# A change to a kernel

A Trainium2 kernel in raw Bass. Each change is traced through the code before it is run; then its result is given, and at the end why.

## The inputs

The reference program's inputs, by name, type and shape:

~~~text
L0_attn_hidden_states: float32 [4, 1024, 256]
L0_attn_in_proj_w: float32 [256, 1024]
L0_attn_conv_w: float32 [512, 4]
L0_attn_conv_b: float32 [512]
L0_attn_x_proj_w: float32 [512, 96]
L0_attn_dt_proj_w: float32 [64, 512]
L0_attn_dt_bias: float32 [512]
L0_attn_A_log: float32 [512, 16]
L0_attn_D_param: float32 [512]
L0_attn_out_proj_w: float32 [512, 256]
L0_ffn_gate_w: float32 [8, 256]
L0_ffn_gate_b: float32 [8]
L0_ffn_w1: float32 [8, 256, 512]
L0_ffn_b1: float32 [8, 512]
L0_ffn_w2: float32 [8, 512, 256]
L0_ffn_b2: float32 [8, 256]
L1_attn_Wqa: float32 [256, 64]
L1_attn_Wqb: float32 [64, 256]
L1_attn_Wkva: float32 [256, 32]
L1_attn_Wkvb: float32 [32, 128]
L1_attn_Wout: float32 [256, 256]
L1_attn_bout: float32 [256]
L1_ffn_gate_w: float32 [256, 8]
L1_ffn_w1: float32 [8, 256, 1024]
L1_ffn_w2: float32 [8, 1024, 256]
~~~

## The kernel

This version passes the check below. Parts that the changes do not touch are left out, as marked.

~~~python
from contextlib import ExitStack
import numpy as np
import concourse.bass as bass
from concourse import mybir
F32 = mybir.dt.float32
BF16 = mybir.dt.bfloat16
I32 = mybir.dt.int32
ALU = mybir.AluOpType
ACT = mybir.ActivationFunctionType
AX = mybir.AxisListType.X
P = 128
BANK = 512
BATCH, SEQ, DM = 4, 1024, 256
TOK = BATCH * SEQ
NT = TOK // P
TPB = SEQ // P
KC = DM // P
# ... lines 18 to 22 left out
class Names:
    def __init__(self, nc, ctx, stage):
        self.nc, self.ctx, self.stage = nc, ctx, stage
    def sb(self, name, shape, dt=F32):
        return self.ctx.enter_context(self.nc.sbuf_tensor(f"{self.stage}_{name}", shape, dt))
    def sem(self, name):
        return self.nc.alloc_semaphore(name=f"{self.stage}_{name}")
class Loads:
    def __init__(self, n, name, pairs):
        self.loaded, self.pairs = n.sem(f"{name}_loaded"), pairs
        self.total = 16 * len(pairs)
    def start(self, sp):
        for dst, src in self.pairs:
# ... lines 36 to 42 left out
CH = 512
# ... lines 44 to 62 left out
    def __init__(self, n):
        self.dt, self.du = n.sb("dt0", [P, SEQ]), n.sb("du0", [P, SEQ])
        self.pick = n.sb("pick", [3 * NBC, len(SCAN_DVE), P], BF16)
        self.turn = n.sb("turn", [3 * NBC, NBC], BF16)
        self.bT = n.sb("bT", [P, TPB, len(SCAN_ACT)])
        self.duT = n.sb("duT", [P, TPB, P])
        self.pick_made, self.a_step = n.sem("pick_made"), n.sem("a_step")
        self.dt_in = n.sem("dt_in0")
        self.bT_psum, self.bT_made = n.sem("bT_psum"), n.sem("bT_made")
        self.duT_psum, self.duT_made = n.sem("duT_psum"), n.sem("duT_made")
def norm_front(nc, g, load_from, bc_parts, dram, weights, for_scan, early):
    with ExitStack() as ctx:
        n = Names(nc, ctx, "front")
        PS, X, ident = g["PS"], g["X"], g["ident"]
        w_in, w_x, w_dt, taps, cbias, w_in_loads, loads = weights
        rows_of, a_neg, _, _, scan_loads = for_scan
        HALVES = SEQ // BANK
        TC = CH // P
# ... lines 81 to 86 left out
        xnT = n.sb("xnT", [P, 2, KC, CH])
# ... lines 88 to 124 left out
        STEPS = range(NCH + 2)
# ... lines 126 to 378 left out
        def _(dve):
# ... lines 380 to 411 left out
            def convolve(q, m):
                h = q % HB
                acc = PS[:, CBANK, :]
                for tap in range(NTAP):
                    src = xpad[:, m, h * CH + tap:h * CH + tap + CH]
# ... lines 417 to 530 left out
def scan_weights(n, g):
# ... lines 532 to 534 left out
    w_out = n.sb("w_out", [P, MT, DM])
# ... lines 536 to 541 left out
CG = 4
GW = P // CG
class Rows:
    def __init__(self):
        self.by_act = list(range(0, 10)) + list(range(16, 20)) + list(range(24, 28))
        self.by_pool = list(range(10, 16)) + list(range(20, 24))
        self.by_dve = list(range(28, 32))
        self.groups = [(0, 16), (16, 24), (24, 32)]
        self.pairs_by_dve = (14, 15)
    def made(self, owner, pair):
        return sum(t < 2 * pair + 2 for t in owner)
    def copied(self, pair):
        return sum(p not in self.pairs_by_dve for p in range(pair + 1)), sum(p in self.pairs_by_dve for p in range(pair + 1))
def mamba_scan(nc, g, bc_parts, dram, weights, early, odd_rows, xn_rows, x_rows):
    with ExitStack() as ctx:
        n = Names(nc, ctx, "scan")
        PS, X, ident = g["PS"], g["X"], g["ident"]
        _, a_neg, d_par, w_out, _ = weights
# ... lines 560 to 562 left out
        NHC, NH = 4, 3
# ... lines 564 to 573 left out
        scaled = n.sb("scaled", [P, TPB, P])
# ... lines 575 to 585 left out
        YB, OB, TB = 4, 6, 7
# ... lines 587 to 596 left out
        TC = CH // P
# ... lines 598 to 628 left out
        def unit(b, m, s):
# ... lines 630 to 641 left out
        def _(sp):
# ... lines 643 to 655 left out
            def rows(r, b):
# ... lines 657 to 712 left out
        def _(pe):
# ... lines 714 to 834 left out
            def gate(r):
# ... lines 836 to 857 left out
        def _(act):
# ... lines 859 to 873 left out
            def scale(b, m, i, first):
                k = NA * (b * MT + m) + i
                if i == 0:
                    act.wait_ge(duT_made, HALVES * (b * MT + m + 1))
                for half in range(HALVES):
                    if not (first and i == 0):
                        act.wait_ge(act_bu, HALVES * (k - 1) + half + 1)
                    for t in range(half * TPB // HALVES, (half + 1) * TPB // HALVES):
                        op = act.activation(scaled[:, t, :], duT[:, t, :], ACT.Copy, scale=bT[:, t, i:i + 1])
                    op.then_inc(scaled_made, 1)
            def decay(b, m, s, first):
                if not (first and s < 2):
                    act.wait_ge(scanned, unit(b, m, s) - 1)
                to = dA[:, s % 2, :] if by_pool(s) is None else pair_of(s)
# ... lines 888 to 937 left out
        def _(dve):
# ... lines 939 to 975 left out
            def group(b, m, first, last, out):
                before = (b, m - 1) if m else (b - 1, MT - 1)
                for s in range(NST):
# ... lines 979 to 981 left out
                    step = out_step(m, s, out)
# ... lines 983 to 1095 left out
def gate_weights(n, gate, bias=None):
# ... lines 1097 to 1106 left out
ROW = DM + NE
# ... lines 1108 to 1115 left out
def route_consts(n, g):
# ... lines 1117 to 1120 left out
    own = n.sb("own", [P, 1])
# ... lines 1122 to 1125 left out
def route_top2(nc, g, ids, owner, xn_rows, consts, ahead):
    with ExitStack() as ctx:
        n = Names(nc, ctx, "route")
        PS = g["PS"]
        before_p, tile_no, tile_start, lanes, own, loads = consts
        order = g["order"]
# ... lines 1132 to 1160 left out
        STEPS = [(0, 8), (8, 16), (16, 24), (24, 28), (28, NT)]
        TC = CH // P
        WB, TB, IB = 3, 4, 2
# ... lines 1164 to 1195 left out
        def _(dve):
# ... lines 1197 to 1202 left out
            for r in range(NCH // CG):
                src = PS[:, r, :].rearrange("p (i j e) -> p j i e", i=TC, j=CG)[:, :, :, 0:NE]
                dst = probs[:, r * CG * TC:(r + 1) * CG * TC, :].rearrange("p (j i) e -> p j i e", j=CG)
# ... lines 1206 to 1290 left out
def experts_top2(nc, g, weights, ids, owner, xn_rows, sums):
    with ExitStack() as ctx:
        n = Names(nc, ctx, "ffn1")
        PS, ident = g["PS"], g["ident"]
# ... lines 1295 to 1310 left out
        XT, HB_, YB = 0, 2, 6
        HALF_HC = HC // 2
        def hidden(s, c):
# ... lines 1314 to 1445 left out
NH, NKV, HD = 16, 4, 16
QL, KVL = 64, 32
LOW = QL + KVL
GH = NH // NKV
NQK = NH + NKV
PARTS = 3
VW = 32
BIG = -1e30
# ... lines 1454 to 1466 left out
def norm_project(nc, g, load_from, v_all, heads, q_dram, k_dram, out_sem, weights, ahead):
    with ExitStack() as ctx:
        n = Names(nc, ctx, "proj")
        PS, X, ident = g["PS"], g["X"], g["ident"]
        TC = CH // P
# ... lines 1472 to 1479 left out
        xnT = n.sb("xnT", [P, 2, KC, CH])
# ... lines 1481 to 1498 left out
        LB, UB, TB, XB = 0, 1, 3, 6
# ... lines 1500 to 1504 left out
        def _(sp):
            src = load_from[0].rearrange("b (t p) c -> p (b t) c", p=P)
# ... lines 1507 to 1536 left out
        def _(pe):
# ... lines 1538 to 1563 left out
            def turn_heads(c):
                pe.wait_ge(roped, 2 * (c + 1))
                for blk in range(NB3):
                    rows = rows_of_block[blk]
# ... lines 1568 to 1589 left out
        def _(act):
# ... lines 1591 to 1604 left out
            def copy_up(c):
# ... lines 1606 to 1608 left out
                for i in range(TC):
                    act.wait_ge(up_psum, TC * c + i + 1)
                    bank = PS[:, UB + i % 2, :]
                    act.activation(qk[:, c % 2, i, :, :], bank[:, 0:NQK * HD].rearrange("p (h d) -> p h d", h=NQK),
                                   ACT.Copy).then_inc(up_copied, 1)
                    act.activation(v_all[:, c * TC + i, :, 0:HD], bank[:, NQK * HD:NQK * HD + NKV * HD]
                                   .rearrange("p (h d) -> p h d", h=NKV), ACT.Copy).then_inc(up_copied, 1)
            def first_part(c):
                if c >= 2:
                    act.wait_ge(out_sem[c % 2], 16 * NB3 * (c // 2))
                for blk in range(NB3):
                    rows = rows_of_block[blk]
                    act.wait_ge(t_psum, NB3 * c + blk + 1)
                    act.activation(parts[0:rows, c % 2, blk, 0, :], PS[0:rows, TB + blk, :], ACT.Copy).then_inc(part_act, 1)
            def second_part(c):
                for blk in range(NB3):
                    rows = rows_of_block[blk]
                    act.wait_ge(part_dve, 2 * NB3 * c + blk + 1)
                    act.activation(parts[0:rows, c % 2, blk, 1, :], rest[0:rows, blk, :], ACT.Copy).then_inc(part_act, 1)
# ... lines 1628 to 1652 left out
        def _(dve):
# ... lines 1654 to 1680 left out
            def chain_to_nmr(k):
# ... lines 1682 to 1685 left out
                dve.reciprocal(rstd[:, at], rstd[:, at]).then_inc(small, 1)
# ... lines 1687 to 1689 left out
            def last_parts(c, part):
                for blk in range(NB3):
                    rows = rows_of_block[blk]
                    dve.wait_ge(part_act, 2 * NB3 * c + (part - 1) * NB3 + blk + 1)
                    if part == 1 and c:
                        dve.wait_ge(part_dve, 2 * NB3 * (c - 1) + NB3 + blk + 1)
                    src = PS[0:rows, TB + blk, :] if part == 1 else rest[0:rows, blk, :]
                    dst = rest[0:rows, blk, :] if part == 1 else parts[0:rows, c % 2, blk, 2, :]
                    dve.tensor_tensor(dst, src, parts[0:rows, c % 2, blk, part - 1, :], ALU.subtract).then_inc(part_dve, 1)
            def by_cos(c):
# ... lines 1700 to 1704 left out
                dve.tensor_tensor(rq[:, s, :, :, :], qk[:, s, :, :, :],
                                  cos[:, s * TC:(s + 1) * TC, None, :].to_broadcast(full), ALU.mult).then_inc(cos_done, 1)
# ... lines 1707 to 1714 left out
            dve.memset(v_all[:, :, :, :], 0.0).then_inc(v_zero, 1)
            dve.wait_ge(v_zero, 1)
            dve.memset(v_all[:, :, :, HD:HD + 1], 1.0).then_inc(v_set, 1)
# ... lines 1718 to 1742 left out
        def _(pool):
# ... lines 1744 to 1767 left out
            pool.memset(heads[1][KR:KM, :, :], 1.0).then_inc(k_set, 1)
# ... lines 1769 to 1786 left out
KB = SEQ // P
NU = BATCH * NKV
STEPS = [(0, kb) for kb in range(KB // 2)] + [(1, kb) for kb in range(KB)]
NSTEP = len(STEPS)
PIECES = [
    [(0, 0, 0, 4, P), (1, 0, 0, 2, 2 * P), (1, 0, 2, 2, 2 * P)] + [(t, 0, j, 1, (t + 1) * P) for t in (2, 3) for j in range(GH)],
    [(4, 0, j, 1, BANK) for j in range(GH)] + [(4, 1, 0, 4, P)] +
# ... lines 1794 to 1828 stand in the diff
    return mask_f, bout, loads
def load_heads(sp, heads, q_dram, k_dram, w):
    Q, K, q_in = heads
    b, kv = divmod(w, NKV)
    for r in range(len(QPART)):
        rows = slice(r * HD, (r + 1) * HD)
        sp.dma_start(Q[rows, kv, :, :],
                     q_dram[QPART[r], kv * GH * HD:(kv + 1) * GH * HD, b * SEQ:(b + 1) * SEQ]
# ... lines 1837 to 1843 stand in the diff
        mask_f, bout, loads = weights
        mask = n.sb("mask", [P, P], BF16)
        ident_b = n.sb("ident_b", [P, P], BF16)
# ... lines 1847 to 1869 stand in the diff
        def cuts_through(w, x):
            return 2 * (w * KB + sum(on_diagonal(y) for y in range(x + 1)))
        def first_column(x):
            h, kb = STEPS[x]
            return max(0, kb * P - h * BANK)
        @block.sync
        def _(sp):
            def send_maxima(w, h):
                b, kv = divmod(w, NKV)
                sp.wait_ge(m_cut, 2 * w + h + 1)
                sp.dma_start(m_dram[b, kv, h, :, :].rearrange("n (r p) -> r n p", p=P), m_parts[:, :, :]).then_inc(m_out, 16)
                sp.wait_ge(m_out, 16 * (2 * w + h + 1))
                sp.dma_start(Q[KR:KM, kv, :, h * BANK:(h + 1) * BANK],
                             m_dram[b, kv, h, :, :].rearrange("n (j t) -> n j t", j=GH)).then_inc(m_in[kv], 16)
            send_maxima(0, 0)
            for out in out_sem:
                sp.wait_ge(out, 8 * 3 * NCH)
# ... lines 1887 to 1898 stand in the diff
            loads.wait(pool)
            for w in range(NU):
                for x in range(NSTEP):
                    if on_diagonal(x):
                        for pair in range(2):
                            pool.wait_ge(pt_made, 2 * (NSTEP * w + x) + pair + 1)
# ... lines 1905 to 1910 stand in the diff
        def _(pe):
            loads.wait(pe)
            pe.wait_ge(consts, 2)
            def maxima_scores(w, h, i, k):
                b, kv = divmod(w, NKV)
# ... lines 1916 to 1922 stand in the diff
                                   K[0:KR, kv, k0:k0 + width], start=True, stop=not diagonal, skip_group_check=True)
                    if diagonal:
                        mm = pe.matmul(PS[:, k % NSB, at + width - P:at + width], ident_b[:, :], mask[:, :],
                                       start=False, stop=True, skip_group_check=True)
                mm.then_inc(piece_made, 1)
            def turn_maxima(w, h, k):
                if h == 0:
                    pe.wait_ge(piece_read, order[maxima_of(w, 0)[-1]] + 1)
                else:
# ... lines 1932 to 1943 stand in the diff
                    if k >= NSB:
# ... lines 1945 to 1954 stand in the diff
                if kb == 0 and pair == 0:
                    pe.wait_ge(m_in[kv], 16 * (2 * b + h + 1))
                if num >= 2:
                    pe.wait_ge(pt_made, num - 1)
                lo = first_column(x)
                for z in range(2):
                    mm = pe.matmul(PS[:, ST + 2 * pair + z, 0:BANK - lo], K[:, kv, kb * P:(kb + 1) * P],
                                   Q[:, kv, 2 * pair + z, h * BANK + lo:(h + 1) * BANK],
                                   start=True, stop=True, skip_group_check=True)
                mm.then_inc(st_made, 1)
# ... lines 1965 to 1971 stand in the diff
                    pe.wait_ge(pt_made, 2 * (NSTEP * w + x + 1))
                lo = first_column(x)
                for j in range(GH):
                    mm = pe.matmul(PS[j * VW:(j + 1) * VW, OB, lo:BANK], v_all[:, b * KB + kb, kv, :],
                                   pt[:, (NSTEP * w + x) % 4, j, 0:BANK - lo],
                                   start=kb == 0, stop=kb == HK * (h + 1) - 1, skip_group_check=True)
                mm.then_inc(pv_done, 1)
            pieces(fill)
            for w in range(NU):
                for x in range(NSTEP):
# ... lines 1982 to 1984 left out
                    pieces(in_unit[w][x][1])
                    if x:
                        weigh_v(w, x - 1)
                    elif w:
# ... lines 1989 to 2002 stand in the diff
                    for pair in range(2):
                        act.wait_ge(st_made, 2 * at + pair + 1)
                        if pair == 0 and at >= 4:
                            act.wait_ge(pv_done, at - 3)
                        width = BANK - first_column(x)
                        act.activation(pt[:, at % 4, 2 * pair:2 * pair + 2, 0:width],
                                       PS[:, ST + 2 * pair:ST + 2 * pair + 2, 0:width], ACT.Exp, scale=HD ** -0.5).then_inc(pt_made, 1)
                    if x == 0 and w:
                        copy_out(w - 1, 1)
                    if x == HK:
                        copy_out(w, 0)
            copy_out(NU - 1, 1)
        @block.vector
# ... lines 2016 to 2030 stand in the diff
                dve.wait_ge(piece_read, k + 1)
                dve.tensor_tensor(m_lo[:, w % 2, 1, :, :], m_lo[:, w % 2, 1, :, :], m_hi[:, w % 2, :, :],
                                  ALU.max).then_inc(m_whole, 1)
            def cut(w, h, k):
                turn = 2 * w + h
                src = PS[0:GH * HK, k % NSB, 0:P]
                if turn:
                    dve.wait_ge(m_out, 16 * turn)
                dve.tensor_scalar(m_parts[:, 0, :], src, -1.0, None, ALU.mult).then_inc(m_step, 1)
                dve.wait_ge(m_step, 2 * turn + 1)
                dve.scalar_tensor_tensor(out=m_rest[:, :], in0=src, scalar=-1.0, in1=m_parts[:, 0, :],
                                         op0=ALU.mult, op1=ALU.subtract).then_inc(piece_read, 1)
                dve.wait_ge(piece_read, k + 1)
# ... lines 2044 to 2059 stand in the diff
                    dve.wait_ge(piece_made, k + 1)
                    if e[0] == "max":
# ... lines 2062 to 2094 stand in the diff
        GROUPS = [(0, 16), (16, 24), (24, 28), (28, 32)]
        BY_ACT = list(range(0, 24, 2)) + [24, 25, 28, 29]
        BY_POOL = list(range(1, 24, 2)) + [26, 27]
# ... lines 2098 to 2110 left out
                if count:
                    eng.wait_ge(made, count)
        @block.sync
# ... lines 2114 to 2119 stand in the diff
                sp.dma_start(dst[:, first:last, :], xn_all[:, first:last, :]).then_inc(rows_out, 16)
# ... lines 2121 to 2138 stand in the diff
                if pair == PAIRS - 1:
                    pe.wait_ge(turned_dve, 1)
            def turn_xn(pair):
                wait_tiles(pe, 2 * pair + 2)
                if pair >= TURN_BANKS:
                    wait_copied(pair - TURN_BANKS)
# ... lines 2145 to 2159 left out
            def by_token(r):
                pe.wait_ge(lt_copied, r + 1)
                pe.wait_ge(o_added, NT)
                for i in range(TC):
# ... lines 2164 to 2173 stand in the diff
            score(0)
            turn_xn(PAIRS - 4)
            turn_xn(PAIRS - 3)
            by_token(0)
            turn_xn(PAIRS - 2)
            turn_xn(PAIRS - 1)
            score(1)
# ... lines 2181 to 2192 stand in the diff
                act.activation(rstd[:, at], var[:, at], ACT.Sqrt).then_inc(std_done, 1)
            def normalise(t):
                group = next(k for k, (first, last) in enumerate(GROUPS) if first <= t < last)
                act.wait_ge(small, CHAIN * (group + 1))
                act.activation(xn_all[:, t, :], X[:, t, :], ACT.Identity, scale=rstd[:, t:t + 1],
                               bias=nmr[:, t:t + 1]).then_inc(xn_act, 1)
            def copy_pair(pair):
                act.wait_ge(xnT_psum, pair + 1)
                act.activation(turned(pair), bank_of_pair(pair), ACT.Copy).then_inc(turned_act, 1)
            def copy_lt(r):
# ... lines 2203 to 2209 stand in the diff
                    normalise(NORM_AT[t])
                if t in COPY_AT:
                    copy_pair(COPY_AT[t])
# ... lines 2213 to 2225 left out
        def _(dve):
            def add_o(t):
                dve.wait_ge(o_psum, t + 1)
                dve.tensor_tensor(X[:, t, :], X[:, t, :], PS[:, OB + t % 2, 0:DM], ALU.add).then_inc(o_added, 1)
            def count(t):
                dve.wait_ge(o_added, t + 1)
# ... lines 2232 to 2248 left out
            def finish(k):
# ... lines 2250 to 2252 left out
                dve.reciprocal(rstd[:, at], rstd[:, at]).then_inc(small, 1)
                dve.wait_ge(small, done + 8)
                dve.scalar_tensor_tensor(out=nmr[:, at], in0=mean[:, at], scalar=-1.0, in1=rstd[:, at],
                                         op0=ALU.mult, op1=ALU.mult).then_inc(small, 1)
            ends = {last: k for k, (_, last) in enumerate(GROUPS)}
            for t in range(NT):
# ... lines 2259 to 2264 stand in the diff
                    finish(ends[t - 1])
            count(NT - 1)
            chain(3)
            finish(3)
            dve.wait_ge(small, 4 * CHAIN)
            for t in BY_DVE:
                dve.tensor_scalar(xn_all[:, t, :], X[:, t, :], rstd[:, t:t + 1], nmr[:, t:t + 1],
                                  ALU.mult, ALU.add).then_inc(xn_dve, 1)
            dve.wait_ge(xnT_psum, PAIRS)
# ... lines 2274 to 2279 stand in the diff
                    if first <= t < last:
                        pool.tensor_scalar(xn_all[:, t, :], X[:, t, :], rstd[:, t:t + 1], nmr[:, t:t + 1],
                                           ALU.mult, ALU.add).then_inc(xn_pool, 1)
SCORES = 6
# ... lines 2284 to 2301 left out
def choose_experts(nc, g, lane, vals, xn_rows, out_rows, consts):
    with ExitStack() as ctx:
        n = Names(nc, ctx, "choose")
        PS, X, ident = g["PS"], g["X"], g["ident"]
# ... lines 2306 to 2317 left out
        slot, second = ([n.sb(f"{x}{q}", [P, NT, w]) for q, w in enumerate(width_of)] for x in ("slot", "second"))
# ... lines 2319 to 2332 left out
        TC = CH // P
# ... lines 2334 to 2339 left out
        place_base = m.sb("base", [P, BATCH, HALF])
# ... lines 2341 to 2356 left out
        HB, YB, XB, LB = 0, 4, 6, 7
# ... lines 2358 to 2509 left out
        def _(dve):
# ... lines 2511 to 2516 left out
            for r in range(NCH // CG):
                src = PS[:, SCORES + r, :].rearrange("p (i j e) -> p j i e", i=TC, j=CG)[:, :, :, 0:NE]
                dst = probs[:, r * CG * TC:(r + 1) * CG * TC, :].rearrange("p (j i) e -> p j i e", j=CG)
# ... lines 2520 to 2564 left out
            def places(q):
# ... lines 2566 to 2601 left out
                for hf in range(HALF):
                    dve.tensor_tensor(vals[:, hf, 0:2, :, of], inside[q][:, hf, None, :, :].to_broadcast([P, 2, NT, ne]),
                                      place[:, :, :, None].to_broadcast([P, 2, NT, ne]), ALU.mult).then_inc(vals_made, 1)
# ... lines 2605 to 2630 left out
            def lists(e, first):
# ... lines 2632 to 2639 left out
                part = lambda v: found[:, :, :, v]
                dve.scalar_tensor_tensor(out=ids_f[:, :, :], in0=part(1), scalar=float(P), in1=part(0),
                                         op0=ALU.mult, op1=ALU.add).then_inc(found_step, 1)
                dve.tensor_tensor(found[:, :, :, 2], part(2), part(3), ALU.add).then_inc(found_step, 1)
                dve.wait_ge(found_step, FOUND_STEPS * (e + 1) + 3)
                mine = bass.ds(e, 1)
# ... lines 2646 to 2650 left out
            def body(e, s, first, last):
                for pr in range(PAIRS):
                    if pr == 1 and not last:
                        lists(e + 2, False)
                    for z in range(2):
# ... lines 2656 to 2659 left out
                        dve.tensor_tensor(y[:, pr, z * HALF:(z + 1) * HALF, :], PS[:, YB + z, :].rearrange("p (h c) -> p h c", h=HALF),
                                          gates[:, bass.ds(e, 1), b, :].rearrange("p e h -> p (e h)")[:, :, None]
                                          .to_broadcast([P, HALF, DM]), ALU.mult).then_inc(y_ready, 1)
# ... lines 2663 to 2732 left out
    for gate in ("gate1", "gate2"):
        a[gate] = np.ascontiguousarray(np.pad(a[gate], ((0, 0), (0, GW - NE))))
    return a
def constants():
    r = np.arange(3 * NBC) % NBC
    e, p = np.arange(NE), np.arange(P)
    rows = lambda v: np.ascontiguousarray(np.broadcast_to(v, (P, v.size)), dtype=np.float32)
    freq = (1.0 / np.float32(10000.0) ** (np.arange(0, HD, 2, dtype=np.float32) / np.float32(HD))).astype(np.float32)
    angle = np.arange(SEQ, dtype=np.float32)[:, None] * freq[None, :]
    ones = 4 ** np.arange(DIGITS - 1, -1, -1)
    hidden = np.where(p[None, :] > p[:, None], BIG, 0.0)
# ... lines 2744 to 2750 stand in the diff
        "c_order": rows(NE - e),
        "c_before_p": (p[:, None] < p[None, :]).astype(np.float32),
        "c_tile_no": rows(np.arange(SLOT_TILES)),
        "c_tile_start": rows(np.arange(NT) * P),
        "c_digit_i": np.ascontiguousarray(np.broadcast_to(np.outer(ones, [1, 2, 3]).reshape(-1), (P, DIGITS * TRIALS)),
# ... lines 2756 to 2762 left out
def scratch(nc, name, shape, dt=F32):
    return nc.dram_tensor(f"scratch_{name}", shape, dt).ap()
def mamba_layer(nc, g, odd_rows, xn_rows, x_rows, load_from=None):
    dram = {k: scratch(nc, k, [BATCH, MT, P, SEQ]) for k in ("dt", "du", "x", "z")}
# ... lines 2767 to 2776 left out
def top2_layer(nc, g, xn_rows, x_rows, odd_rows):
    with ExitStack() as whole:
# ... lines 2779 to 2781 left out
        weights = top2_weights(nm, g)
        with ExitStack() as routing:
            consts = route_consts(Names(nc, routing, "moe1r"), g)
# ... lines 2785 to 2787 left out
def attention_layer(nc, g, load_from=None):
    q_dram = scratch(nc, "q", [PARTS, NH * HD, TOK], BF16)
    k_dram = scratch(nc, "k", [PARTS, NKV * HD, TOK], BF16)
    m_dram = scratch(nc, "m", [BATCH, NKV, 2, PARTS, GH * BANK], BF16)
    with ExitStack() as whole:
        na = Names(nc, whole, "attn")
        v_all = na.sb("v_all", [P, NT, NKV, VW])
        Q = na.sb("Q", [KM, NKV, GH, SEQ], BF16)
        K = na.sb("K", [KM, NKV, SEQ], BF16)
        q_in = [na.sem(f"q_in{i}") for i in range(NKV)]
        heads = (Q, K, q_in)
        out_sem = [na.sem(f"out_parts{i}") for i in range(2)]
        for_attention = attention_weights(na, g)
# ... lines 2801 to 2811 stand in the diff
        nm = Names(nc, whole, "moe2")
        lane = nm.sb("lane", [P, NT, NE])
        vals = nm.sb("vals", [P, HALF, VALS, NT, NE], BF16)
        with ExitStack() as routing:
            nr = Names(nc, routing, "moe2r")
            consts = choose_consts(nr, g)
            with ExitStack() as rows:
                nx = Names(nc, rows, "moe2r")
# ... lines 2820 to 2826 stand in the diff
    g = dict(g)
    ctx.enter_context(nc.allow_non_contiguous_dma(reason="per-channel vectors of a few hundred values"))
    g["PS"] = ctx.enter_context(nc.psum_tensor("banks", [P, 8, BANK], F32))
    g["X"] = n.sb("X", [P, NT, DM])
    g["ident"] = n.sb("ident", [P, P])
    g["order"] = n.sb("order", [P, NE])
# ... lines 2833 to 2835 left out
def program(nc, g, out):
    with ExitStack() as ctx:
        g = shared(nc, ctx, g)
        odd_rows = scratch(nc, "odd_rows", [TOK + P, DM])
        xn_rows = scratch(nc, "xn_gates", [TOK + P, ROW])
        x_rows = scratch(nc, "x_rows", [TOK + P, DM])
        with nc.cleanup_on_exit():
# ... lines 2843 to 2850 stand in the diff
    arrays = relayout({short: np.ascontiguousarray(inputs[name]) for short, name in INPUTS.items()})
    arrays.update(constants())
    nc = bacc.Bacc("TRN2", target_bir_lowering=False, num_devices=1)
# ... lines 2854 to 2860 left out
~~~

## The check

Each version is built for the chip and then run in the instruction-level simulator with its race detector on. The run must end, and the outputs must be finite and agree with the reference within bounds. A version can fail by a data race, a semaphore race, a deadlock, NaN or inf, wrong values, a read of memory that it has not written, or a refusal by the build. The simulator fills memory that was never written with NaN and refuses most reads of bytes that still belong to an earlier tile.

## Change 1, to the kernel above

~~~diff
--- before.py
+++ after.py
@@ -1794,35 +1794,63 @@
     [(5, 0, j, 1, BANK) for j in range(GH)] + [(5, 1, 0, 2, 2 * P), (5, 1, 2, 2, 2 * P)] +
     [(t, part, j, 1, min((t + 1) * P - part * BANK, BANK)) for t in (6, 7) for part in range(2) for j in range(GH)],
 ]
-SHARES = (3, 3, 5, 2, 3, 5, 4, 4, 5, 3, 3, 2)
+SHARES = (3, 3, 4, 2, 3, 4, 4, 4, 5, 3, 3, 2)
 SLOTS = 3
-LOWEST = -3e38
 def maxima_of(w, h):
     return [("max", w, h, i) for i in range(len(PIECES[h]))]
 def unit_events(w):
     if w + 1 == NU:
-        return [[[("m_turn", w, 1)], [], []], [[], [], [("o_turn", w - 1, 1)]]] + [[[], [], []] for _ in range(3)] + \
-            [[[], [], [("o_turn", w, 0)]]] + [[[], [], []] for _ in range(NSTEP - 6)]
+        return [[[("m_turn", w, 1)], [], []]] + [[[], [], []] for _ in range(NSTEP - 1)]
     events = maxima_of(w + 1, 0) + maxima_of(w + 1, 1)
-    events.insert(16, ("o_turn", w, 0))
-    events.insert(18, ("m_turn", w + 1, 0))
+    events.insert(17, ("m_turn", w + 1, 0))
     events.insert(1, ("m_turn", w, 1))
-    events.insert(6, ("o_turn", w - 1, 1) if w else None)
     out, at = [], 0
     for share in SHARES:
         mine = events[at:at + share]
-        out.append([[e for e in mine[share * i // SLOTS:share * (i + 1) // SLOTS] if e] for i in range(SLOTS)])
+        out.append([mine[share * i // SLOTS:share * (i + 1) // SLOTS] for i in range(SLOTS)])
         at += share
     assert at == len(events)
     return out
 def schedule():
     units = [unit_events(w) for w in range(NU)]
     fill = maxima_of(0, 0) + [("m_turn", 0, 0)] + maxima_of(0, 1)
-    ending = [("o_turn", NU - 1, 1)]
-    in_order = fill + [e for unit in units for step in unit for slot in step for e in slot] + ending
-    return fill, units, ending, {e: k for k, e in enumerate(in_order)}
+    in_order = fill + [e for unit in units for step in unit for slot in step for e in slot]
+    return fill, units, {e: k for k, e in enumerate(in_order)}
+class HeadOutputs:
+    def __init__(self, nc, n):
+        right = lambda name, shape: nc.alloc_sbuf_tensor(f"attn_{name}", shape, F32, side="right")
+        self.dense, self.ot, self.sums = right("o_dense", [P, KC, TOK]), right("ot", [P, SEQ]), right("sums", [P, SEQ])
+        self.dram = scratch(nc, "o", [NU, P, SEQ])
+        self.copied, self.put, self.inverted, self.scaled = (n.sem(x) for x in ("ot_copied", "o_put", "inverted", "scaled"))
+        self.taken = [n.sem(f"o_taken{i}") for i in range(2)]
+    def send(self, sp, w):
+        sp.wait_ge(self.copied, 2 * w + 2)
+        sp.dma_start(self.dram[w, :, :], self.ot[:, :]).then_inc(self.put, 16)
+    def take(self, sp, w):
+        b, kv = divmod(w, NKV)
+        sp.wait_ge(self.put, 16 * (w + 1))
+        if w >= 2:
+            sp.wait_ge(self.scaled, w - 1)
+        for j in range(GH):
+            first = kv % 2 * GH * HD + j * HD
+            to = slice(first, first + HD)
+            sp.dma_start(self.dense[to, kv // 2, b * SEQ:(b + 1) * SEQ], self.dram[w, j * VW:j * VW + HD, :]
+                         ).then_inc(self.taken[w % 2], 16)
+            sp.dma_start(self.sums[to, :], self.dram[w, j * VW + HD:j * VW + HD + 1, :].to_broadcast([HD, SEQ])
+                         ).then_inc(self.taken[w % 2], 16)
+    def invert(self, dve, w):
+        rows = slice(w % 2 * GH * HD, (w % 2 + 1) * GH * HD)
+        dve.wait_ge(self.taken[w % 2], 16 * 2 * GH * (w // 2 + 1))
+        dve.reciprocal(self.sums[rows, :], self.sums[rows, :]).then_inc(self.inverted, 1)
+    def scale(self, pool, w):
+        b, kv = divmod(w, NKV)
+        rows = slice(kv % 2 * GH * HD, (kv % 2 + 1) * GH * HD)
+        own = self.dense[rows, kv // 2, b * SEQ:(b + 1) * SEQ]
+        pool.wait_ge(self.inverted, w + 1)
+        pool.tensor_tensor(own, own, self.sums[rows, :], ALU.mult).then_inc(self.scaled, 1)
+        pool.wait_ge(self.scaled, w + 1)
 def attention_weights(n, g):
-    mask_f = n.sb("mask_f", [P, BANK])
+    mask_f = n.sb("mask_f", [P, P])
     bout = n.sb("bout", [P, DM])
     loads = Loads(n, "attn", [(mask_f[:, :], g["c_mask"]),
                               (bout[:, :], g["bout"][None, :].to_broadcast([P, DM]))])
@@ -1837,7 +1865,7 @@
                      .rearrange("(h d) t -> d h t", d=HD)).then_inc(q_in[kv], 16)
         sp.dma_start(K[rows, kv, :], k_dram[KPART[r], kv * HD:(kv + 1) * HD, b * SEQ:(b + 1) * SEQ]
                      ).then_inc(q_in[kv], 16)
-def attention(nc, g, v_all, heads, o_all, w_out, q_dram, k_dram, m_dram, out_sem, weights):
+def attention(nc, g, v_all, heads, outs, w_out, q_dram, k_dram, m_dram, out_sem, weights):
     with ExitStack() as ctx:
         n = Names(nc, ctx, "attn")
         PS, X, ident = g["PS"], g["X"], g["ident"]
@@ -1847,23 +1875,20 @@
         HK = KB // 2
         Q, K, q_in = heads
         pt = n.sb("pt", [P, 4, GH, BANK])
-        ot = n.sb("ot", [P, SEQ])
         m_lo = n.sb("m_lo", [P, 2, 2, GH, HK])
         m_hi = n.sb("m_hi", [P, 2, GH, HK])
         m_rest = n.sb("m_rest", [GH * HK, P])
         m_parts = n.sb("m_parts", [GH * HK, PARTS, P], BF16)
-        inv = n.sb("inv", [P, KB, GH])
         consts = n.sem("consts")
         m_in = [n.sem(f"m_in{i}") for i in range(NKV)]
         x_biased, w_loaded = n.sem("x_biased"), n.sem("w_loaded")
         piece_made, piece_read = n.sem("piece_made"), n.sem("piece_read")
-        st_made, pt_made, pv_done, ot_copied = (n.sem(x) for x in ("st_made", "pt_made", "pv_done", "ot_copied"))
+        st_made, pt_made, pv_done = (n.sem(x) for x in ("st_made", "pt_made", "pv_done"))
         m_whole, m_cut, m_out, m_step = (n.sem(x) for x in ("m_whole", "m_cut", "m_out", "m_step"))
-        o_step = n.sem("o_step")
         future_cut = n.sem("future_cut")
         block = ctx.enter_context(nc.Block())
         NSB, ST, OB = 3, 3, 7
-        fill, in_unit, ending, order = schedule()
+        fill, in_unit, order = schedule()
         def on_diagonal(x):
             h, kb = STEPS[x]
             return kb >= HK * h
@@ -1887,12 +1912,16 @@
             sp.dma_start(w_out[:, :, :], g["wout"].rearrange("(k p) c -> p k c", p=P)).then_inc(w_loaded, 16)
             for w in range(NU):
                 send_maxima(w, 1)
+                if w:
+                    outs.send(sp, w - 1)
                 if w + NKV - 1 < NU:
                     if w:
                         sp.wait_ge(st_made, 2 * NSTEP * w)
                     load_heads(sp, heads, q_dram, k_dram, w + NKV - 1)
                 if w + 1 < NU:
                     send_maxima(w + 1, 0)
+                if w:
+                    outs.take(sp, w - 1)
             sp.wait_ge(w_loaded, 16)
         @block.gpsimd
         def _(pool):
@@ -1905,6 +1934,9 @@
                             own = pt[:, (NSTEP * w + x) % 4, 2 * pair:2 * pair + 2, 0:P]
                             pool.affine_select(own, own, pattern=[[0, 2], [1, P]], compare_op=ALU.is_ge, fill=0.0, base=0,
                                                channel_multiplier=-1).then_inc(future_cut, 1)
+                    if x == HK and w >= 2:
+                        pool.wait_ge(future_cut, cuts_through(w, x))
+                        outs.scale(pool, w - 2)
                 for t in (2 * w, 2 * w + 1):
                     pool.tensor_tensor(X[:, t, :], X[:, t, :], bout[:, :], ALU.add).then_inc(x_biased, 1)
         @block.tensor
@@ -1916,7 +1948,7 @@
                 if (h, i) == (0, 0):
                     pe.wait_ge(q_in[kv], 16 * 2 * len(QPART) * (b + 1))
                 tile, part, j0, nj, width = PIECES[h][i]
-                k0, diagonal = part * BANK, (tile + 1) * P - part * BANK < BANK
+                k0, diagonal = part * BANK, (tile + 1) * P - part * BANK <= BANK
                 for z in range(nj):
                     at = z * width
                     mm = pe.matmul(PS[:, k % NSB, at:at + width], Q[0:KR, kv, j0 + z, tile * P:(tile + 1) * P],
@@ -1932,12 +1964,6 @@
                     pe.wait_ge(m_whole, w + 1)
                 pe.transpose(PS[0:GH * HK, k % NSB, 0:P], m_lo[:, w % 2, h, :, :].rearrange("p j i -> p (j i)"),
                              ident[:, :]).then_inc(piece_made, 1)
-            def turn_out(w, h, k):
-                pe.wait_ge(ot_copied, 2 * w + h + 1)
-                for i in range(4):
-                    at = h * BANK + i * P
-                    mm = pe.transpose(PS[:, k % NSB, i * P:(i + 1) * P], ot[:, at:at + P], ident[:, :])
-                mm.then_inc(piece_made, 1)
             def pieces(events):
                 for e in events:
                     k = order[e]
@@ -1945,10 +1971,8 @@
                         pe.wait_ge(piece_read, k - NSB + 1)
                     if e[0] == "max":
                         maxima_scores(*e[1:], k)
-                    elif e[0] == "m_turn":
+                    else:
                         turn_maxima(*e[1:], k)
-                    else:
-                        turn_out(*e[1:], k)
             def scores_t(w, x, pair):
                 (b, kv), (h, kb) = divmod(w, NKV), STEPS[x]
                 num = 2 * (NSTEP * w + x) + pair
@@ -1965,7 +1989,7 @@
             def weigh_v(w, x):
                 (b, kv), (h, kb) = divmod(w, NKV), STEPS[x]
                 if kb == 0 and (w or h):
-                    pe.wait_ge(ot_copied, 2 * w + h)
+                    pe.wait_ge(outs.copied, 2 * w + h)
                 if on_diagonal(x):
                     pe.wait_ge(future_cut, cuts_through(w, x))
                 else:
@@ -1989,14 +2013,13 @@
                         weigh_v(w - 1, NSTEP - 1)
                     pieces(in_unit[w][x][2])
             weigh_v(NU - 1, NSTEP - 1)
-            pieces(ending)
         @block.scalar
         def _(act):
             def copy_out(w, h):
                 act.wait_ge(pv_done, NSTEP * w + (HK if h == 0 else NSTEP))
                 if w:
-                    act.wait_ge(o_step, 2 * w + h - 1)
-                act.activation(ot[:, h * BANK:(h + 1) * BANK], PS[:, OB, :], ACT.Copy).then_inc(ot_copied, 1)
+                    act.wait_ge(outs.put, 16 * w)
+                act.activation(outs.ot[:, h * BANK:(h + 1) * BANK], PS[:, OB, :], ACT.Copy).then_inc(outs.copied, 1)
             for w in range(NU):
                 for x in range(NSTEP):
                     at = NSTEP * w + x
@@ -2016,15 +2039,11 @@
         def _(dve):
             dve.tensor_copy(ident_b[:, :], ident[:, :]).then_inc(consts, 1)
             loads.wait(dve)
-            dve.tensor_copy(mask[:, :], mask_f[:, BANK - P:BANK]).then_inc(consts, 1)
+            dve.tensor_copy(mask[:, :], mask_f[:, :]).then_inc(consts, 1)
             dve.wait_ge(consts, 2)
             def take_max(w, h, i, k):
                 tile, part, j0, nj, width = PIECES[h][i]
                 dst = m_hi[:, w % 2, j0:j0 + nj, tile - HK] if part else m_lo[:, w % 2, h, j0:j0 + nj, tile % HK]
-                if (tile + 1) * P - part * BANK == BANK:
-                    src = PS[:, k % NSB, :]
-                    dve.tensor_tensor_reduce(src, src, mask_f[:, :], 1.0, LOWEST, ALU.add, ALU.max, dst).then_inc(piece_read, 1)
-                    return
                 dve.tensor_reduce(dst, PS[:, k % NSB, 0:nj * width].rearrange("p (j x) -> p j x", j=nj), AX, ALU.max
                                   ).then_inc(piece_read, 1)
             def whole(w, k):
@@ -2044,16 +2063,6 @@
                 dve.tensor_copy(m_parts[:, 1, :], m_rest[:, :]).then_inc(m_step, 1)
                 dve.wait_ge(m_step, 2 * turn + 2)
                 dve.tensor_tensor(m_parts[:, 2, :], m_rest[:, :], m_parts[:, 1, :], ALU.subtract).then_inc(m_cut, 1)
-            def divide_out(w, h, k):
-                b, kv = divmod(w, NKV)
-                src = PS[:, k % NSB, :].rearrange("p (i j c) -> p i j c", i=4, j=GH)
-                to = slice(h * 4, h * 4 + 4)
-                tiles = slice(b * KB + h * 4, b * KB + h * 4 + 4)
-                dve.reciprocal(inv[:, to, :], src[:, :, :, HD]).then_inc(o_step, 1)
-                dve.wait_ge(o_step, 2 * w + h + 1)
-                dve.tensor_tensor(o_all[:, tiles, kv * GH * HD:(kv + 1) * GH * HD].rearrange("p i (j d) -> p i j d", j=GH),
-                                  src[:, :, :, 0:HD], inv[:, to, :, None].to_broadcast([P, 4, GH, HD]),
-                                  ALU.mult).then_inc(piece_read, 1)
             def pieces(events):
                 for e in events:
                     k = order[e]
@@ -2062,33 +2071,31 @@
                         take_max(*e[1:], k)
                         if e == maxima_of(e[1], 1)[-1]:
                             whole(e[1], k)
-                    elif e[0] == "m_turn":
+                    else:
                         cut(*e[1:], k)
-                    else:
-                        divide_out(*e[1:], k)
             pieces(fill)
             for w in range(NU):
                 for x in range(NSTEP):
                     for slot in in_unit[w][x]:
                         pieces(slot)
-            pieces(ending)
-def project_scores(nc, g, o_all, w_out, xnT, xn_all, rows_to, gate, ahead):
+                    if x == HK and w >= 2:
+                        outs.invert(dve, w - 2)
+def project_scores(nc, g, outs, w_out, xnT, xn_all, rows_to, gate, ahead):
     with ExitStack() as ctx:
         n = Names(nc, ctx, "oln")
         PS, X, ident = g["PS"], g["X"], g["ident"]
         gate_w, _, gate_loads = gate
-        oT = n.sb("oT", [P, 2, KC, P])
         stats = n.sb("stats", [P, NT, 6])
         mean, var, rstd, nmr, diff = (n.sb(x, [P, NT]) for x in ("mean", "var", "rstd", "nmr", "diff"))
         lt = n.sb("lt", [P, TOK // CG])
-        oT_psum, oT_copied, o_psum, o_added = (n.sem(x) for x in ("oT_psum", "oT_copied", "o_psum", "o_added"))
+        o_psum, o_added = n.sem("o_psum"), n.sem("o_added")
         stats_done, small, std_done = n.sem("stats_done"), n.sem("small"), n.sem("std_done")
         xn_act, xn_pool, xn_dve, xnT_psum = n.sem("xn_act"), n.sem("xn_pool"), n.sem("xn_dve"), n.sem("xnT_psum")
         turned_dve, turned_act, rows_out = n.sem("turned_dve"), n.sem("turned_act"), n.sem("rows_out")
         lt_psum, lt_copied, tok_psum = n.sem("lt_psum"), n.sem("lt_copied"), n.sem("tok_psum")
         block = ctx.enter_context(nc.Block())
         PAIRS = NT // 2
-        TURN_BANKS, GB, OTB, OB = 3, 3, 4, 6
+        TURN_BANKS, GB, OB = 3, 3, 6
         CHAIN = 9
         ROUNDS = NCH // CG
         TC = CH // P
@@ -2114,6 +2121,8 @@
         def _(sp):
             for loads in ahead:
                 loads.start(sp)
+            outs.send(sp, NU - 1)
+            outs.take(sp, NU - 1)
             dst = rows_to.rearrange("(t p) c -> p t c", p=P)
             for first, last in GROUPS:
                 wait_tiles(sp, last)
@@ -2121,18 +2130,13 @@
             sp.wait_ge(rows_out, 16 * len(GROUPS))
         @block.tensor
         def _(pe):
-            def turn_o(t):
-                if t >= 2:
-                    pe.wait_ge(oT_copied, t - 1)
-                for c in range(KC):
-                    mm = pe.transpose(PS[:, OTB + t % 2, c * P:(c + 1) * P], o_all[:, t, c * P:(c + 1) * P], ident[:, :])
-                mm.then_inc(oT_psum, 1)
             def project(t):
-                pe.wait_ge(oT_copied, t + 1)
+                if t % TPB == 0:
+                    pe.wait_ge(outs.scaled, NKV * (t // TPB + 1))
                 if t >= 2:
                     pe.wait_ge(o_added, t - 1)
                 for c in range(KC):
-                    mm = pe.matmul(PS[:, OB + t % 2, 0:DM], oT[:, t % 2, c, :], w_out[:, c, :], start=c == 0, stop=c == KC - 1)
+                    mm = pe.matmul(PS[:, OB + t % 2, 0:DM], outs.dense[:, c, t * P:(t + 1) * P], w_out[:, c, :], start=c == 0, stop=c == KC - 1)
                 mm.then_inc(o_psum, 1)
             def wait_copied(pair):
                 pe.wait_ge(turned_act, min(pair, PAIRS - 2) + 1)
@@ -2164,10 +2168,7 @@
                     mm = pe.transpose(PS[:, SCORES + r, i * P:(i + 1) * P], lt[:, r * CH + i * P:r * CH + (i + 1) * P], ident[:, :])
                 mm.then_inc(tok_psum, 1)
             gate_loads.wait(pe)
-            turn_o(0)
             for t in range(NT):
-                if t + 1 < NT:
-                    turn_o(t + 1)
                 project(t)
                 if t in TURN_AT:
                     turn_xn(TURN_AT[t])
@@ -2181,12 +2182,6 @@
             by_token(1)
         @block.scalar
         def _(act):
-            def copy_oT(t):
-                act.wait_ge(oT_psum, t + 1)
-                if t >= 2:
-                    act.wait_ge(o_psum, t - 1)
-                act.activation(oT[:, t % 2, :, :].rearrange("p c x -> p (c x)"), PS[:, OTB + t % 2, 0:KC * P],
-                               ACT.Copy).then_inc(oT_copied, 1)
             def root(k):
                 at = slice(*GROUPS[k])
                 act.wait_ge(small, CHAIN * k + 7)
@@ -2203,7 +2198,6 @@
                 act.wait_ge(lt_psum, r + 1)
                 act.activation(lt[:, r * CH:(r + 1) * CH], PS[:, GB, :], ACT.Copy).then_inc(lt_copied, 1)
             for t in range(NT):
-                copy_oT(t)
                 if t in ROOT_AT:
                     root(ROOT_AT[t])
                 if t in NORM_AT:
@@ -2259,6 +2253,8 @@
                 add_o(t)
                 if t:
                     count(t - 1)
+                if t in (8, 12):
+                    outs.invert(dve, NU - 2 + (t == 12))
                 if t in ends:
                     chain(ends[t])
                 if t - 1 in ends:
@@ -2274,6 +2270,8 @@
             dve.tensor_copy(turned(PAIRS - 1), bank_of_pair(PAIRS - 1)).then_inc(turned_dve, 1)
         @block.gpsimd
         def _(pool):
+            outs.scale(pool, NU - 2)
+            outs.scale(pool, NU - 1)
             for k, (first, last) in enumerate(GROUPS[:3]):
                 pool.wait_ge(small, CHAIN * (k + 1))
                 for t in BY_POOL:
@@ -2744,7 +2742,7 @@
     return {
         "c_cos": np.repeat(np.cos(angle), 2, axis=1).astype(np.float32),
         "c_sin": np.sin(angle).astype(np.float32),
-        "c_mask": np.concatenate([np.zeros((P, BANK - P)), hidden], axis=1).astype(np.float32),
+        "c_mask": hidden.astype(np.float32),
         "c_zeros": np.zeros((P, NH * HD), np.float32),
         "c_ident": np.eye(P, dtype=np.float32),
         "c_rows_of": (r[:, None] == np.arange(NBC)[None, :]).astype(np.float32),
@@ -2801,11 +2799,11 @@
         with ExitStack() as front:
             for_project = project_weights(Names(nc, front, "attn"), g)
             norm_project(nc, g, load_from, v_all, heads, q_dram, k_dram, out_sem, for_project, for_attention[-1])
-        o_all = nc.alloc_sbuf_tensor("attn_o_all", [P, NT, DM], F32, side="right")
+        outs = HeadOutputs(nc, na)
         w_out = nc.alloc_sbuf_tensor("attn_w_out", [P, KC, DM], F32, side="right")
-        attention(nc, g, v_all, heads, o_all, w_out, q_dram, k_dram, m_dram, out_sem, for_attention)
-    return o_all, w_out
-def lists_layer(nc, g, o_all, w_out, out):
+        attention(nc, g, v_all, heads, outs, w_out, q_dram, k_dram, m_dram, out_sem, for_attention)
+    return outs, w_out
+def lists_layer(nc, g, outs, w_out, out):
     xn_rows = scratch(nc, "xn_rows", [TOK, DM])
     out_rows = out.rearrange("b t c -> (b t) c")
     with ExitStack() as whole:
@@ -2820,7 +2818,7 @@
                 xnT = nx.sb("xnT", [P, KC, TOK])
                 xn_all = nx.sb("xn_all", [P, NT, DM])
                 gate = gate_weights(nx, g["gate2"])
-                project_scores(nc, g, o_all, w_out, xnT, xn_all, xn_rows, gate, ahead=(gate[-1], consts[-1]))
+                project_scores(nc, g, outs, w_out, xnT, xn_all, xn_rows, gate, ahead=(gate[-1], consts[-1]))
             choose_experts(nc, g, lane, vals, xn_rows, out_rows, consts)
 def shared(nc, ctx, g):
     n = Names(nc, ctx, "all")
@@ -2843,8 +2841,8 @@
             mamba_layer(nc, g, odd_rows, xn_rows, x_rows, load_from=g["x"])
         with nc.cleanup_on_exit():
             x = top2_layer(nc, g, xn_rows, x_rows, odd_rows)
-            o_all, w_out = attention_layer(nc, g, load_from=x)
-            lists_layer(nc, g, o_all, w_out, out)
+            outs, w_out = attention_layer(nc, g, load_from=x)
+            lists_layer(nc, g, outs, w_out, out)
 def kernel(**inputs):
     import concourse.bacc as bacc
     from concourse.bass_utils import run_bass_kernel_spmd
~~~

### Trace

1. The diff, hunk by hunk.
- `SHARES`, `unit_events`, `schedule`: the `o_turn` events and `ending` go.
- `HeadOutputs`: right-side `dense`, `ot`, `sums`, DRAM `scratch_o`, semaphores `copied`, `put`, `inverted`, `scaled`, `taken[2]`.
- `mask_f` becomes `[P, P]`, as does `c_mask`; `diagonal` uses `<=`; `take_max` loses its fused branch.
- SP gains `send` and `take`, Pool `scale`, DVE `invert`; `turn_out` and `divide_out` go; `copy_out` and `weigh_v` use `outs`.
- `project_scores`: `turn_o`, `copy_oT`, `oT` and banks 4 and 5 go; `project` reads `outs.dense`; unit 15's send and take, and units 14 and 15's invert and scale, move here.
- Call signatures follow.

2. Event counts. `PIECES[0]` has 3+8 = 11 entries and `PIECES[1]` has 4+1+4+2+16 = 27, so `events` holds 38 plus two turns = 40. The new shares sum to 3+3+4+2+3+4+4+4+5+3+3+2 = 40, so the assert holds. The old list had 38+4 = 42 and its shares summed to 42. `m_turn(w+1, 0)` still follows 17 maxima pieces, past the 11 it needs. Each remaining event increments `piece_made` and `piece_read` once (`tensor_reduce`, or the `scalar_tensor_tensor` in `cut`), so the bank recycling by `k - NSB + 1` still counts right.

3. Is every diagonal masked once? Tile 3 part 0 gives 512 <= 512, and tile 7 part 1 gives 1024-512 = 512; both now take the PE mask. Tile 4 part 0 gives 640 and stays unmasked. The mask matmul covers columns 384:512 with `start=False`, directly after the `start=True` matmul wrote them. The Trainium skill's PSUM page says a matmul without `first_mm` adds where the bit is set, and those columns' bits are set. `mask` is copied from all of `mask_f[:, :]`, which is loaded from a `[P, P]` `hidden`; the shapes agree. The reduce sees nj*width = 512 with nj = 1, as other wide pieces do.

4. `ot` and its DRAM copy. `copy_out(w, 0)` and `copy_out(w, 1)` raise `copied` to 2w+2; `send(w)` waits for exactly that. `copy_out(w, *)` waits `put >= 16*w`, meaning send(w-1) has landed and `ot` is free. Since send(w) needs both copies of unit w, only one send is ever in flight, and 16 increments cannot mix between sends. `take(w)` waits `put >= 16*(w+1)` before reading that DRAM slab. For w = 0 `copy_out` does not wait on `put`, and no send came before it. `weigh_v` waits `copied >= 2*w+h` before restarting bank 7: for (0, h=1) that is 1, for (15, h=1) it is 31. All 128 rows of bank 7 are written, since four outputs of VW = 32 rows start at full width with kb = 0.

5. `taken`, `sums`, `dense`. Each take issues 2*4 DMAs, 128 increments on `taken[w % 2]`. `invert(w)` waits 128*(w//2+1): w = 0 gives 128, w = 7 gives 512, w = 15 gives 1024. Could take(w+2) add to the same semaphore early? It waits `scaled >= w+1`, reached only after scale(w), which needs invert(w), which needed the full count. So no mixed count. The same wait frees `sums` rows: parity w%2 equals kv%2 because NKV = 4, so both name rows 0:64 or 64:128. `scale` waits `inverted >= w+1`, which orders it after the dense DMAs through DVE's wait. Pool reads SBUF only, all operands starting at 0 or 64. The 16-partition starts occur only in DMAs.

6. Layout. `dense` row kv%2*64 + j*16 + d in chunk kv//2 is feature kv*64 + j*16 + d. `w_out` is arranged "(k p) c -> p k c", which matches. Column b*SEQ + h*BANK + i*P + p matches the old `o_all` tile b*KB + h*4 + i. Denominators come from row j*VW+HD, where `v_all` was set to 1.0; each is broadcast to that head's 16 rows. `project` takes 128 tokens per tile as `lhsT`, giving tokens on the output partitions.

7. Does the middle unit w = 7 deadlock? SP first does send_maxima(7,1), released by cut(7,1) in step 0. send(6) waits `copied >= 14`, given by copy_out(6,1), which ACT does at unit 7 x = 0 after PE's weigh_v(6,11). ACT's copy_out(7,0) at x = 4 needs `put >= 112`, from that send(6). take(6), after send_maxima(8,0), waits `scaled >= 5`: scale(4), done by Pool at unit 6 x = 4. DVE's invert(5) at unit 7 x = 4 needs take(5), issued in SP's iteration 6 after send_maxima(7,0). That take waits for scale(3), in unit 5. Pool's scale(5) blocks after x = 4; PE through step 4 needs cuts only through x = 3, already made. `cuts_through(w, 4)` counts only Pool's own earlier selects. No cycle.

8. First and last units. At w = 0 SP sends and takes nothing; at w = 2 Pool and DVE start with unit 0. At w = 15 they finish unit 13, and SP issues send(14) and take(14). The next block sends and takes unit 15: it waits `copied >= 32`, `put >= 256` and `scaled >= 14`, the last met by scale(13). Does the tail lock in `project_scores`? `project(0)` needs `scaled >= 4`, `project(8)` 8, `project(16)` 12: all below the 14 already made. DVE inverts 14 at t = 8 and 15 at t = 12, so Pool reaches 16 before `project(24)`. Pool's normalising follows its two scales, but group 0 needs `chain(0)` after t = 16 anyway. PE's early projections therefore need nothing from Pool beyond unit 13.

9. Bank 7 across the blocks. `project(1)` writes bank OB+1 = 7 while the last `copy_out(NU-1, 1)` read bank 7; no printed wait in the new block orders PE behind it. Is it open? The two are in different `nc.Block()` scopes. The Block code is not printed. The passing version also hands work over there: Pool's final bias writes to `X` precede DVE's `add_o` reads with no printed wait on `x_biased`. That points to an engine join at Block exit but does not state it; a small residue stays. The new DMAs in flight past the block end have semaphore waits at their consumers.

10. Removed pacing in `project_scores`. `copy_oT` left ACT with `root`, `normalise` and copies, each with its own wait on `small` or `xnT_psum`. PE's OB reuse still waits `o_added >= t-1`. Banks 4 and 5 lose all users here. `w_out` was waited on through `w_loaded` before the earlier block ended.

11. Space. `dense` is 2*4096*4 = 32 KiB, as `o_all` was. `ot` and `sums` add 8 KiB on the right; attention gives back 4 KiB of `ot`, 1.5 KiB of mask and `inv`, and `project_scores` gives back 2 KiB of `oT`. The right side has no printed release before `choose_experts`, whose buffers are left out. That total cannot be formed, so a refusal there remains possible but unsupported.

12. Weighing. The riskiest new access is `take` overwriting `sums` two units later, closed by `sp.wait_ge(self.scaled, w - 1)`; the riskiest wait chain is the tail inversion, closed by `t in (8, 12)` preceding `project(24)`. What remains is the unprinted Block join and the unprinted space in `choose_experts`. The forecast is that this version should pass.

Verdict before the run: it passes the check (chance of passing: 80 in 100).

### Result

The version passed the check. It also gave the right result on a Trainium2 chip.

## Why change 1 passed

A near version failed with a data race:

~~~text
RaceCondition: Serialization hazard (Pool instruction with Q7 core 0 reading SBUF partitions 64-79 then Pool instruction with Q7 core 4 reading SBUF partitions 64-79): the earlier instruction is Pool instruction #651 and engine Pool is only synchronized with Pool instructions through #650 when the current instruction issues; two Q7 cores both reading, or both writing, the same 16 SBUF partitions at the same time can corrupt data and hang the Pool engine (seen on trn2 hardware). Make the Pool engine wait for the earlier instruction's completion before it issues the current one.
Earlier instruction:
[cut]
~~~

From that version to this one:

~~~diff
--- before.py
+++ after.py
@@ -1849,4 +1849,5 @@
         pool.wait_ge(self.inverted, w + 1)
         pool.tensor_tensor(own, own, self.sums[rows, :], ALU.mult).then_inc(self.scaled, 1)
+        pool.wait_ge(self.scaled, w + 1)
 def attention_weights(n, g):
     mask_f = n.sb("mask_f", [P, P])
@@ -1935,4 +1936,5 @@
                                                channel_multiplier=-1).then_inc(future_cut, 1)
                     if x == HK and w >= 2:
+                        pool.wait_ge(future_cut, cuts_through(w, x))
                         outs.scale(pool, w - 2)
                 for t in (2 * w, 2 * w + 1):
~~~

The riskiest place is Pool's `scale`. For odd `w`, `rows` is 64:128, so its operands start at partition 64 and Q7 core 0 reads partitions 64-79. The `affine_select` on `pt` spans all 128 partitions from 0, so there core 4 reads 64-79. The message gives the rule: two Q7 cores reading, or both writing, the same 16 partitions at once is a hazard, and Pool must wait for the earlier instruction to complete. The GPSIMD page also says consecutive Pool instructions are no barrier between cores.

Two waits keep it right. `pool.wait_ge(self.scaled, w + 1)` after the multiply holds back the next full-width Pool instruction. `pool.wait_ge(future_cut, cuts_through(w, x))` before `outs.scale(pool, w - 2)` makes the earlier selects finish: at `x == HK`, that is 2*(8w+4).

The near version lacked both. Its message has core 0 earlier and core 4 later, which fits an odd `scale` followed by a full-width instruction. Likely that is the next `affine_select`; the message does not name the pair. The first wait answers that order, the second its mirror, for which no separate run is shown.

`scale(NU - 1)` in `project_scores` ends with the same wait, before the full-width `tensor_scalar`.

The trace in hindsight. One step slips, without harm: step 10 gives each of ACT's remaining copies a wait on `small` or `xnT_psum`, but `copy_lt` waits on `lt_psum`. Steps 4, 5, 7 and 8 closed the real risks of semaphores and buffer reuse, and their recounted numbers hold, as does step 2's event count: 40 events, 128 per take, 512, 1024, `scaled >= 14`. The trace nevertheless missed the Pool hazard. Step 5 notes operands "starting at 0 or 64" without mapping cores to partitions, and step 7 reads `cuts_through(w, 4)` as a deadlock question. The two waits that matter were never credited, so the forecast lacked that ground. Step 9's Block join and step 11's space rested on left-out lines. The result shows that neither fails here: the build accepted the kernel, no race was reported, and the chip gave the right result. How the join works stays unprinted.

To carry over. When a change adds a Pool compute instruction whose operands start at a partition other than 0, count the Q7 cores from that start and check for a completion wait or an explicit drain between it and each Pool instruction before or after it in which another core reads the same 16 partitions that it reads, or writes the same 16 that it writes.
